# Second-choice pass of the MoE combine: an accumulating scatter into the output is replaced by first-choice results staged in DRAM, reloaded by tile and summed on VectorE

A Trainium2 kernel in raw Bass, reviewed for correctness before it was run.

## The reference

~~~python
import numpy as np
import jax
import jax.numpy as jnp
def _softmax(x, axis=-1):
    return jax.nn.softmax(x, axis=axis)
def _gelu(x):
    return jax.nn.gelu(x, approximate=True)
def _silu(x):
    return jax.nn.silu(x)
def _sigmoid(x):
    return jax.nn.sigmoid(x)
def _layernorm(x, axis=-1, eps=1e-05):
    m = jnp.mean(x, axis=axis, keepdims=True)
    v = jnp.var(x, axis=axis, keepdims=True)
    return (x - m) / jnp.sqrt(v + eps)
def _scatter_add(tgt, idx, src, axis=0):
    return tgt.at[idx].add(src)
def _segment_sum(src, seg, n):
    return jax.ops.segment_sum(src, seg, n)
kernel_name = 'mk_adj_ffn_d1_adj_r2_e6e06a'
def setup_inputs(seed: int=0):
    np.random.seed(seed)
    _w = jnp.asarray
    def _rec_inputs():
        import jax
        import jax.numpy as jnp
        _gk = jax.random.key(seed)
        x = -0.0002928 + 1 * jax.random.normal(jax.random.fold_in(_gk, 1), (128, 64, 128), jnp.float32)
        _a = jax.random.bernoulli(jax.random.fold_in(_gk, 2), 0.125, (128, 64, 64))
        _a = jnp.logical_or(_a, jnp.swapaxes(_a, -1, -2))
        _a = jnp.logical_or(_a, jnp.eye(64, dtype=bool))
        _af = _a.astype(jnp.float32)
        _af = _af * jax.random.uniform(jax.random.fold_in(_gk, 3), (128, 64, 64), jnp.float32, 0.05, 1)
        adj = _af
        return (x, adj)
    x, adj = _rec_inputs()
    def _L0_gnn_setup():
        import jax, jax.numpy as jnp
        import numpy as np
        B, N, D, H = (8, 1024, 128, 512)
        RMS_EPS = 1e-06
        def _rmsnorm(h, w, eps=RMS_EPS):
            var = jnp.mean(jnp.square(h), axis=-1, keepdims=True)
            return h * jax.lax.rsqrt(var + eps) * w
        key = jax.random.key(seed)
        ks = jax.random.split(key, 5)
        x = jax.random.normal(ks[0], (B, N, D), dtype=jnp.float32)
        adjacency = jax.random.uniform(ks[1], (B, N, N), dtype=jnp.float32)
        epsilon = jnp.zeros((), dtype=jnp.float32)
        W1 = jax.random.normal(ks[2], (D, H), dtype=jnp.float32) * (1.0 / np.sqrt(D))
        b1 = jnp.zeros((H,), dtype=jnp.float32)
        rms_weight = jnp.ones((H,), dtype=jnp.float32)
        W2 = jax.random.normal(ks[3], (H, D), dtype=jnp.float32) * (1.0 / np.sqrt(H))
        b2 = jnp.zeros((D,), dtype=jnp.float32)
        return {'x': x, 'adjacency': adjacency, 'epsilon': epsilon, 'W1': W1, 'b1': b1, 'rms_weight': rms_weight, 'W2': W2, 'b2': b2}
    _L0_gnn_all = _L0_gnn_setup()
    _L0_gnn_in = {k: v for k, v in _L0_gnn_all.items() if k in ('epsilon', 'W1', 'b1', 'rms_weight', 'W2', 'b2')}
    del _L0_gnn_all
    def _L0_ffn_setup():
        import jax, jax.numpy as jnp
        import numpy as np
        TOP_K = 2
        key = jax.random.key(seed)
        ks = jax.random.split(key, 4)
        B, L, D, H, E = (8, 2048, 128, 512, 8)
        s = 0.02
        return {'x': jax.random.normal(ks[0], (B, L, D), jnp.float32), 'Wg': jax.random.normal(ks[1], (D, E), jnp.float32) * s, 'bg': jnp.zeros((E,), jnp.float32), 'W1': jax.random.normal(ks[2], (E, D, H), jnp.float32) * s, 'b1': jnp.zeros((E, H), jnp.float32), 'W2': jax.random.normal(ks[3], (E, H, D), jnp.float32) * s, 'b2': jnp.zeros((E, D), jnp.float32)}
    _L0_ffn_all = _L0_ffn_setup()
    _L0_ffn_in = {k: v for k, v in _L0_ffn_all.items() if k in ('Wg', 'bg', 'W1', 'b1', 'W2', 'b2')}
    del _L0_ffn_all
    return {'x': x, 'adj': adj, 'L0_gnn_epsilon': _L0_gnn_in['epsilon'], 'L0_gnn_W1': _L0_gnn_in['W1'], 'L0_gnn_b1': _L0_gnn_in['b1'], 'L0_gnn_rms_weight': _L0_gnn_in['rms_weight'], 'L0_gnn_W2': _L0_gnn_in['W2'], 'L0_gnn_b2': _L0_gnn_in['b2'], 'L0_ffn_Wg': _L0_ffn_in['Wg'], 'L0_ffn_bg': _L0_ffn_in['bg'], 'L0_ffn_W1': _L0_ffn_in['W1'], 'L0_ffn_b1': _L0_ffn_in['b1'], 'L0_ffn_W2': _L0_ffn_in['W2'], 'L0_ffn_b2': _L0_ffn_in['b2']}
def reference(x, adj, L0_gnn_epsilon, L0_gnn_W1, L0_gnn_b1, L0_gnn_rms_weight, L0_gnn_W2, L0_gnn_b2, L0_ffn_Wg, L0_ffn_bg, L0_ffn_W1, L0_ffn_b1, L0_ffn_W2, L0_ffn_b2):
    import jax
    import jax.numpy as jnp
    def _L0_gnn_ref(x, adjacency, epsilon, W1, b1, rms_weight, W2, b2):
        import jax, jax.numpy as jnp
        import numpy as np
        B, N, D, H = (8, 1024, 128, 512)
        RMS_EPS = 1e-06
        def _rmsnorm(h, w, eps=RMS_EPS):
            var = jnp.mean(jnp.square(h), axis=-1, keepdims=True)
            return h * jax.lax.rsqrt(var + eps) * w
        neighbor_sum = jnp.einsum('bnm,bmd->bnd', adjacency, x)
        agg = epsilon * x + neighbor_sum
        h = jnp.einsum('bnd,dh->bnh', agg, W1) + b1
        h = jax.nn.silu(_rmsnorm(h, rms_weight))
        out = jnp.einsum('bnh,hd->bnd', h, W2) + b2
        return out
    def _L0_ffn_ref(x, Wg, bg, W1, b1, W2, b2):
        import jax, jax.numpy as jnp
        import numpy as np
        TOP_K = 2
        B, L, D = x.shape
        E = W1.shape[0]
        xf = x.reshape(-1, D)
        gate_logits = xf @ Wg + bg
        top_w, top_i = jax.lax.top_k(gate_logits, TOP_K)
        top_w = jax.nn.softmax(top_w, axis=-1)
        w_dense = jnp.sum(jax.nn.one_hot(top_i, E, dtype=xf.dtype) * top_w[..., None], axis=1)
        out = jnp.zeros_like(xf)
        for e in range(E):
            h = jax.nn.gelu(xf @ W1[e] + b1[e], approximate=False)
            out = out + w_dense[:, e:e + 1] * (h @ W2[e] + b2[e])
        return out.reshape(B, L, D)
    x = x + _L0_gnn_ref(_layernorm(x, axis=-1), adj, L0_gnn_epsilon, L0_gnn_W1, L0_gnn_b1, L0_gnn_rms_weight, L0_gnn_W2, L0_gnn_b2)
    x = x + _L0_ffn_ref(_layernorm(x, axis=-1), L0_ffn_Wg, L0_ffn_bg, L0_ffn_W1, L0_ffn_b1, L0_ffn_W2, L0_ffn_b2)
    return x
_drawn_inputs = setup_inputs
def setup_inputs(seed=0):
    import zlib
    import numpy as np
    out = dict(_drawn_inputs(seed))
    spreads = {'L0_gnn_b1': (0.0, 0.295),
     'L0_gnn_rms_weight': (1.0, 0.2),
     'L0_gnn_b2': (0.0, 0.1),
     'L0_ffn_bg': (0.0, 0.1),
     'L0_ffn_b1': (0.0, 0.566),
     'L0_ffn_b2': (0.0, 0.1)}
    factors = {}
    for name, (base, spread) in spreads.items():
        noise = np.random.default_rng([zlib.crc32(name.encode()), seed]).standard_normal(out[name].shape)
        drawn = base * np.exp(spread * noise) if base else spread * noise
        out[name] = jnp.asarray(drawn.astype(out[name].dtype))
    for name, factor in factors.items():
        out[name] = (out[name] * factor).astype(out[name].dtype)
    return out
~~~

## The kernel before

This version passed the check below.

Parts that the change does not touch are left out, as marked.

~~~python
from contextlib import ExitStack
import numpy as np
import concourse.bass as bass
from concourse import mybir
F32 = mybir.dt.float32
BF16 = mybir.dt.bfloat16
I32 = mybir.dt.int32
U32 = mybir.dt.uint32
ALU = mybir.AluOpType
ACT = mybir.ActivationFunctionType
AX = mybir.AxisListType
P = 128
JT = 4
GROUP = JT * P
SLOTS = 128
TOP_K = 2
RING = 16
BLOCKS = 4
LN_EPS = 1e-5
RMS_EPS = 1e-6
EARLY_GROUPS = 12
STATS_FROM = 5
TOKEN, WEIGHT, MEAN, RSTD, X2 = 0, 1, 3, 4, 5
WID = X2 + P
class Chain:
    def __init__(self, engine, sem):
        self.engine, self.sem, self.n = engine, sem, 0
    def link(self, instruction):
        self.n += 1
        instruction.then_inc(self.sem, 1)
        self.engine.wait_ge(self.sem, self.n)
def moe_gnn(nc, x, x_t, adj_t, epsilon, g_w1, g_b1, vectors, g_w2, g_b2, f_wg, f_bg, f_w1, f_w2, f_b2, out):
    T, D = out.shape
    H = g_w1.shape[1]
    E = f_wg.shape[1]
    NODES = 64
    C = H // P
    G = T // GROUP
    KE = TOP_K * E
    ZW = P + E
    PAY = X2 + ZW
    REGION = T + SLOTS
    DUMMY = E * REGION
    TILES = (T + E * (SLOTS - 1)) // SLOTS
    NT = TOP_K * TILES
    EARLY = (EARLY_GROUPS * GROUP - E * (SLOTS - 1)) // SLOTS
    BLOCK = 2 * C * P + C + P
    OB1, OB2, OW2 = C * P, C * P + C, C * P + C + P
    NV = vectors.shape[0]
    GRW, GB2, FB1 = 0, C, C + 1
    XT_RING, ADJ_RING = 4, 8
    AHEAD = 4
    assert EARLY >= RING + KE and D == P and C == 4 and G > 8 and SLOTS == P
    with ExitStack() as ctx:
        def sb(name, shape, dt=F32):
            return ctx.enter_context(nc.sbuf_tensor(name, shape, dt))
        def sem(name):
            return ctx.enter_context(nc.semaphore(name))
        rows = [nc.dram_tensor(f"dispatched_rows{k}", (DUMMY + SLOTS, WID), F32).ap() for k in range(TOP_K)]
        ident = sb("ident", [P, P])
        eps_ident = sb("eps_ident", [P, P])
        ones = sb("ones", [P, P])
        minus_ones = sb("minus_ones", [P, P])
        ones_bf = sb("ones_bf", [P, P], BF16)
        before = sb("before", [P, P], BF16)
        table_warm = sb("table_warm", [P, 1])
        neg_half = sb("neg_half", [P, 3 * JT])
        expert_no = sb("expert_no", [P, E])
        tile_no = sb("tile_no", [P, 1])
        region_base = sb("region_base", [P, KE])
        pad_rows = sb("pad_rows", [P, WID])
        eps_col = sb("eps_col", [P, 1])
        bg_all = sb("bg_all", [P, E])
        w1b = sb("w1b", [P, H])
        quad = sb("quad", [P, P])
# ... lines 76 to 82 left out
        experts = sb("experts", [P, E * BLOCK])
        block_w = sb("block_w", [P, BLOCKS, OW2])
        spare = block_w[:].rearrange("p b w -> p (b w)")
        w1g = spare[:, 0:H]
        b1_row = spare[0:1, H:2 * H]
        w1b_t, w2_t = (spare[:, i * H:(i + 1) * H].rearrange("p (c d) -> p c d", c=C) for i in (3, 4))
        xs = sb("xs", [P, G * JT, P])
        xs_t = sb("xs_t", [P, XT_RING, GROUP])
        adj_in = sb("adj_in", [P, ADJ_RING, JT, NODES])
# ... lines 92 to 105 left out
        hidden = sb("hidden", [P, C, GROUP])
        payload = sb("payload", [P, G * JT, PAY])
        scaled = sb("scaled", [P, JT, E])
        logits = sb("logits", [P, JT, E])
        top_vals = sb("top_vals", [P, JT, 8])
        top_idx = sb("top_idx", [P, JT, 8], U32)
        top_no = sb("top_no", [P, JT, TOP_K])
        gap = sb("gap", [P, G * JT])
        half_tanh = sb("half_tanh", [P, G * JT])
        chosen = sb("chosen", [P, 2, JT * KE], BF16)
        next_row = sb("next_row", [P, KE])
        row_cand = sb("row_cand", [P, JT, KE])
        row_f = sb("row_f", [P, JT * TOP_K])
        row_idx = sb("row_idx", [P, G, JT * TOP_K], I32)
        region_end = sb("region_end", [P, KE], I32)
        count_i = sb("count_i", [P, KE], I32)
        tiles_i = sb("tiles_i", [P, KE], I32)
        tiles_f = sb("tiles_f", [P, KE])
        zeros_e = sb("zeros_e", [P, E])
# ... lines 125 to 127 left out
        taken_step = sb("taken_step", [P, E])
        first_row = sb("first_row", [P, TOP_K])
        skip = sb("skip", [P, KE])
        passed = sb("passed", [P, KE])
        skipped = sb("skipped", [P, KE])
        tile_expert = sb("tile_expert", [P, TOP_K])
        tile_row = sb("tile_row", [P, TOP_K])
        over = sb("over", [P, TOP_K])
        early_expert = sb("early_expert", [P, 1], I32)
        early_row = sb("early_row", [P, 1], I32)
        expert_tab = sb("expert_tab", [P, TOP_K], I32)
        row_tab = sb("row_tab", [P, TOP_K], I32)
        slot_rows = sb("slot_rows", [P, RING, WID])
        slot_n = sb("slot_n", [P, AHEAD + 1, P])
        slot_t = sb("slot_t", [P, 2, SLOTS])
        gelu_t = sb("gelu_t", [P, 2, C, SLOTS])
        y_bias = sb("y_bias", [P, 2, P])
        y_out = sb("y_out", [P, RING, P])
        ps = ctx.enter_context(nc.psum_tensor("ps", [P, 8, 512], F32))
        H_BANKS, X2_BANK, AGG_BANK, QR_BANK, SM_BANK = 3, 3, 5, 6, 7
        MS, PR, TO = 0, 64, 192
        LAST_GATE, LAST_RANKS, LAST_FIRSTS = 9, 9, 11
        SECONDS_FROM = 3
        SECONDS_LEFT = 3 * (G + 1 - SECONDS_FROM)
        TURN_BANK, Y_BANK, FH_BANKS = 5, X2_BANK, 3
        x_loaded = [sem(f"x_loaded{g}") for g in range(G)]
        adj_loaded = [sem(f"adj_loaded{g}") for g in range(G)]
        xt_loaded = [sem(f"xt_loaded{g}") for g in range(G)]
        w1_loaded = sem("w1_loaded")
        b1_loaded = sem("b1_loaded")
        eps_loaded = sem("eps_loaded")
        gate_loaded = sem("gate_loaded")
        w2_loaded = sem("w2_loaded")
        experts_loaded = sem("experts_loaded")
# ... lines 162 to 201 left out
        ends_ready = sem("ends_ready")
        padded = sem("padded")
        early_table_ready = sem("early_table_ready")
        tables_ready = sem("tables_ready")
        slots_loaded = [sem(f"slots_loaded{r}") for r in range(RING)]
        slots_normed = sem("slots_normed")
        slots_turned = sem("slots_turned")
        slots_copied = sem("slots_copied")
        block_ready = sem("block_ready")
        fh_done = sem("fh_done")
        gelu_ready = sem("gelu_ready")
        y_done = sem("y_done")
        y_chain = sem("y_chain")
        y_ready = sem("y_ready")
        added = [sem(f"added{r}") for r in range(RING)]
        def q_bank(g):
            return 1 if g == 1 else QR_BANK
        def live(g):
            return 0 <= g < G
        def after(engine, semaphore, value):
            if value >= 1:
                engine.wait_ge(semaphore, value)
        def cols(g):
            return slice(g * JT, (g + 1) * JT)
        def mean_sq_of(g):
            return powers_in[:, g - 1, 0, :] if g else mean_sq0[:]
        def rrms_of(g, j):
            return powers[:, g - 1, 0, j:j + 1] if g else rrms0[:, j:j + 1]
        def expert_of(engine, i):
            if i < EARLY:
                place = early_expert[i:i + 1, 0:1]
            elif i < TILES:
                place = expert_tab[i - EARLY:i - EARLY + 1, 0:1]
            else:
                place = expert_tab[i - TILES:i - TILES + 1, 1:2]
            return engine.value_load(place, min_val=0, max_val=(E - 1) * BLOCK)
        def row_of(engine, i):
            if i < EARLY:
                place = early_row[i:i + 1, 0:1]
            elif i < TILES:
                place = row_tab[i - EARLY:i - EARLY + 1, 0:1]
            else:
                place = row_tab[i - TILES:i - TILES + 1, 1:2]
            return engine.value_load(place, min_val=0, max_val=DUMMY)
        block = ctx.enter_context(nc.Block())
        @block.sync
        def _(sp):
            def load_x(g):
                sp.dma_start(xs[:, cols(g), :], x[:, cols(g), :]).then_inc(x_loaded[g], 16)
            def load_adj(g):
                sp.dma_start(adj_in[:, g % ADJ_RING, :, :], adj_t[:, cols(g), :]).then_inc(adj_loaded[g], 16)
            def load_xt(g):
                sp.dma_start(xs_t[:, g % XT_RING, :],
                             x_t[:, g * GROUP:(g + 1) * GROUP]).then_inc(xt_loaded[g], 16)
            load_x(0)
            load_adj(0)
            sp.wait_ge(x_loaded[0], 16)
            for g in range(1, G):
                load_x(g)
# ... lines 261 to 264 left out
            for e in range(E):
                blk = experts[:, e * BLOCK:(e + 1) * BLOCK]
                sp.dma_start(blk[:, 0:H], f_w1[e]).then_inc(experts_loaded, 16)
                sp.dma_start(blk[:, OW2:BLOCK].rearrange("p (c d) -> p c d", c=C),
                             f_w2[e].rearrange("(c p) d -> p c d", p=P)).then_inc(experts_loaded, 16)
                sp.dma_start(blk[:, OB2:OB2 + P],
                             f_b2[e:e + 1, :].to_broadcast([P, P])).then_inc(experts_loaded, 16)
            for g in range(XT_RING, G):
                if g + XT_RING < G:
                    sp.wait_ge(adj_ready, g + XT_RING - ADJ_RING + 1)
                    load_adj(g + XT_RING)
                sp.wait_ge(l2_done, g - XT_RING + 1)
                load_xt(g)
            sp.wait_ge(pool_consts, 5)
            for k in range(TOP_K):
                sp.dma_start(rows[k][DUMMY:DUMMY + SLOTS, :], pad_rows[:]).then_inc(padded, 16)
            def pad(g):
                end = sp.value_load(region_end[0:1, g:g + 1], min_val=0, max_val=DUMMY - SLOTS)
                sp.dma_start(rows[g // E][bass.ds(end, SLOTS), :], pad_rows[:]).then_inc(padded, 16)
            def load_slots(i):
                r = i % RING
                if i >= RING:
                    sp.wait_ge(added[r], 16 * (i // RING))
                first = row_of(sp, i)
                sp.dma_start(slot_rows[:, r, :],
                             rows[i // TILES][bass.ds(first, SLOTS), :]).then_inc(slots_loaded[r], 16)
            sp.wait_ge(early_table_ready, 1)
            sp.wait_ge(early_dispatched, 16 * JT * EARLY_GROUPS)
            for i in range(RING):
                if i < 4:
                    sp.wait_ge((h_done, h_done, prefix_done, l2_done)[i],
                               (C * (G - 2) + 1, C * (G - 1), G - 2, G - 1)[i])
                elif i < 6:
                    sp.wait_ge(h_done, (C * (G - 1) + 1, C * G)[i - 4])
                else:
                    sp.wait_ge(slots_normed, i - 5)
                load_slots(i)
            for i in range(RING, EARLY):
                load_slots(i)
                if i == EARLY - 2 * E:
                    sp.wait_ge(ends_ready, 1)
                if i >= EARLY - 2 * E and i % 2 == 0:
                    pad((i - (EARLY - 2 * E)) // 2)
            sp.wait_ge(tables_ready, 1)
            sp.wait_ge(padded, 16 * (E + TOP_K))
            sp.wait_ge(late_dispatched, 16 * JT * (G - EARLY_GROUPS))
            for i in range(EARLY, TILES):
                load_slots(i)
                if i % 3 == 0 and (i - EARLY) // 3 < E:
                    pad(E + (i - EARLY) // 3)
            sp.wait_ge(padded, 16 * (KE + TOP_K))
            sp.wait_ge(second_dispatched, 16 * JT * G)
            for i in range(TILES, NT):
                load_slots(i)
            for r in range(RING):
                sp.wait_ge(added[r], 16 * len(range(r, NT, RING)))
        @block.gpsimd
        def _(pool):
            pool.memset(ident[:], 0.0).then_inc(pool_consts, 1)
            pool.memset(ones[:], 1.0)
            pool.memset(minus_ones[:], -1.0)
            pool.memset(neg_half[:], -0.5)
            pool.wait_ge(pool_consts, 1)
            pool.affine_select(out=ident[:], in_=ident[:], compare_op=ALU.not_equal, fill=1.0,
                               base=0, pattern=[[-1, P]], channel_multiplier=1).then_inc(pool_consts, 1)
            pool.memset(before[:], 0.0).then_inc(pool_consts, 1)
            pool.memset(ones_bf[:], 1.0)
            pool.memset(pad_rows[:], 0.0)
            pool.iota(expert_no[:], [[1, E]], base=0, channel_multiplier=0,
                      allow_small_or_imprecise_dtypes=True)
# ... lines 335 to 337 left out
            def pow_ln1(g):
                pool.wait_ge(var1_ready, g + 1)
                pool.tensor_tensor(rstd1[:, cols(g)], var1[:, cols(g)], neg_half[:, 0:JT],
                                   ALU.pow).then_inc(rstd1_ready, 1)
            def pow_rms0():
                pool.wait_ge(ms_ready, 1)
                pool.tensor_tensor(rrms0[:], mean_sq0[:], neg_half[:, 0:JT], ALU.pow).then_inc(rrms_ready, 1)
            def pow_step(s):
                first = 0 if live(s + 1) else 1
                last = 1 if s == 0 else 3 if live(s + STATS_FROM - 1) else 2
                if first == 0:
                    pool.wait_ge(ms_ready, s + 2)
                if last > 1:
                    pool.wait_ge(var2_ready, s)
                if last > 2:
                    pool.wait_ge(var1_ready, s + STATS_FROM)
                pool.tensor_tensor(powers[:, s, first:last, :], powers_in[:, s, first:last, :],
                                   neg_half[:, 0:(last - first) * JT].rearrange("p (a j) -> p a j", j=JT),
                                   ALU.pow).then_inc(powers_ready, 1)
            def dispatch(g, j, k):
                if k == 1:
                    signal = second_dispatched
                else:
                    signal = early_dispatched if g < EARLY_GROUPS else late_dispatched
                pool.wait_ge(rows_ready, g + 1)
                pool.wait_ge(rstd_stored, g + 1)
                pool.indirect_dma_start(
                    rows[k], bass.IndirectOffsetOnAxis(row_idx[:, g, j * TOP_K + k:j * TOP_K + k + 1], 0),
                    payload[:, g * JT + j, 0:WID], None).then_inc(signal, 16)
            def second(n):
                dispatch(n // JT, n % JT, 1)
            def write_tile(i):
                r = i % RING
                pool.wait_ge(y_ready, i + 1)
                token = bass.IndirectOffsetOnAxis(slot_rows[:, r, TOKEN:TOKEN + 1].bitcast(I32), 0)
                if i < TILES:
                    pool.indirect_dma_start(out, token, y_out[:, r, :], None, bounds_check=T - 1,
                                            oob_is_err=False).then_inc(added[r], 16)
                else:
                    pool.indirect_dma_start(out, token, y_out[:, r, :], None, bounds_check=T - 1,
                                            oob_is_err=False, compute_op=ALU.add).then_inc(added[r], 16)
            def wait_written(i):
                pool.wait_ge(added[i % RING], 16 * (i // RING + 1))
            pow_ln1(0)
            pow_ln1(1)
            pool.iota(tile_no[:], [[1, 1]], base=0, channel_multiplier=1,
                      allow_small_or_imprecise_dtypes=True)
            pool.memset(pad_rows[:, TOKEN:TOKEN + 1].bitcast(I32), T)
            pool.iota(payload[:, :, TOKEN].bitcast(I32), [[P, G * JT]], base=0,
                      channel_multiplier=1).then_inc(pool_consts, 1)
            pow_rms0()
            pow_step(0)
            pow_ln1(2)
            pow_ln1(3)
            pow_ln1(4)
            for s in range(1, G + 1):
                if s < G:
                    pow_step(s)
                if live(s - 2):
                    dispatch(s - 2, 0, 0)
                    dispatch(s - 2, 1, 0)
                if s >= SECONDS_FROM:
                    second(3 * (s - SECONDS_FROM))
                if s == G:
                    pow_step(s)
                if live(s - 2):
                    dispatch(s - 2, 2, 0)
                    dispatch(s - 2, 3, 0)
                if s >= SECONDS_FROM:
                    second(3 * (s - SECONDS_FROM) + 1)
                    second(3 * (s - SECONDS_FROM) + 2)
            for i in range(NT):
                if LAST_FIRSTS <= i < LAST_FIRSTS + JT:
                    dispatch(G - 1, i - LAST_FIRSTS, 0)
                n = SECONDS_LEFT + (i - 1) // 5 * 2 + (i % 5 == 3)
                if i % 5 in (1, 3) and n < G * JT:
                    second(n)
                if TILES - 8 <= i < TILES - 1:
                    wait_written(2 * i - TILES)
                    wait_written(2 * i - TILES + 1)
                if i == TILES:
                    wait_written(TILES - 2)
                    wait_written(TILES - 1)
                write_tile(i)
        @block.tensor
        def _(pe):
            def bank(b, first, width):
                return ps[:, b, first:first + width]
            def busy(count):
                for _ in range(count):
                    pe.matmul(bank(QR_BANK, 0, P), ones[:], ones[:], start=True, stop=True)
            def setup_w1_t():
                pe.wait_ge(setup_dve, 1)
                for c in range(C):
                    mm = pe.transpose(bank(1, c * P, P), w1b[:, c * P:(c + 1) * P], ident[:])
                mm.then_inc(setup_pe, 1)
            def setup_quad():
                pe.wait_ge(setup_act, 1)
# ... lines 436 to 456 left out
            def aggregate(g):
                pe.wait_ge(xn_ready, g + 1)
                pe.wait_ge(adj_ready, g + 1)
                after(pe, agg_copied, g)
                for j in range(JT):
                    mm = pe.matmul(bank(AGG_BANK, j * P, P), xn[:, g % 3, j, :], adj_blocks[:, g % 4, j, :],
# ... lines 463 to 505 left out
            def prefix(g):
# ... lines 507 to 509 left out
                W = JT * KE
# ... lines 511 to 522 left out
            pe.wait_ge(w1_loaded, 16)
            pe.matmul(bank(0, 0, H), minus_ones[:], w1g, start=False, stop=True).then_inc(setup_pe, 1)
            busy(2)
            aggregate(0)
# ... lines 527 to 582 left out
            def layer2(i):
# ... lines 584 to 590 left out
                for c in range(C):
                    mm = pe.matmul(bank(Y_BANK + i % 2, 0, P), gelu_t[:, i % 2, c, :],
                                   experts[:, bass.ds(at + (OW2 + c * P), P)],
                                   start=(c == 0), stop=(c == C - 1))
                mm.then_inc(y_done, 1)
            pe.wait_ge(early_table_ready, 1)
            turn(0)
# ... lines 598 to 608 left out
        def _(act):
# ... lines 610 to 622 left out
            def turn_w1():
                act.wait_ge(setup_pe, 2)
                act.copy(spare[:, 3 * H:4 * H], ps[:, 1, :]).then_inc(setup_act, 1)
                act.wait_ge(setup_pe, 3)
                act.activation(quad[:], ps[:, 2, 0:P], ACT.Copy, scale=1.0 / H).then_inc(setup_act, 1)
            def turn_w2():
                act.wait_ge(setup_pe, 6)
                act.copy(spare[:, 4 * H:5 * H], ps[:, 3, :]).then_inc(setup_act, 1)
            def silu(s, c):
                act.wait_ge(h_done, C * s + c + 1)
# ... lines 633 to 636 left out
            def tanh(g):
                act.wait_ge(gap_ready, g + 1)
                act.wait_ge(powers_ready, g + 2)
                act.copy(payload[:, cols(g), RSTD], powers[:, g + 1, 1, :]).then_inc(rstd_stored, 1)
                act.activation(half_tanh[:, cols(g)], gap[:, cols(g)], ACT.Tanh, scale=0.5).then_inc(tanh_ready, 1)
            def copy_agg(g):
                act.wait_ge(agg_done, g + 1)
# ... lines 644 to 662 left out
            def copy_slots(i):
                act.wait_ge(slots_turned, i + 1)
                after(act, fh_done, 2 * (i - 1))
                act.copy(slot_t[:, i % 2, :], ps[:, TURN_BANK + i % 2, 0:SLOTS]).then_inc(slots_copied, 1)
            def gelu(i):
                after(act, y_done, i - 1)
                for c in range(C):
                    act.wait_ge(fh_done, 2 * i + c // 2 + 1)
                    act.activation(gelu_t[:, i % 2, c, :],
                                   ps[:, (2 * i + c // 2) % FH_BANKS, c % 2 * SLOTS:(c % 2 + 1) * SLOTS], ACT.Gelu,
                                   bias=block_w[:, i % BLOCKS, OB1 + c:OB1 + c + 1]).then_inc(gelu_ready, 1)
            copy_slots(0)
            for i in range(NT):
# ... lines 676 to 681 left out
        def _(dve):
# ... lines 683 to 687 left out
            def stats1_of(g):
# ... lines 689 to 695 left out
                var = var1[:, cols(g)] if g < STATS_FROM else powers_in[:, g - STATS_FROM + 1, 2, :]
                dve.tensor_scalar(var, mv1[:, cols(g), 1], LN_EPS, None, ALU.add).then_inc(var1_ready, 1)
            def norm1(g):
                if g < STATS_FROM:
# ... lines 700 to 719 left out
            def product(g):
                dve.wait_ge(q_done, g + 1)
                after(dve, ms_done, g)
                dve.tensor_tensor(prod[:], agg[:, g % 3, :], ps[:, q_bank(g), :], ALU.mult).then_inc(prod_ready, 1)
            def mean_square(g):
                dve.wait_ge(ms_done, g + 1)
                dve.tensor_scalar(mean_sq_of(g), ps[:, SM_BANK, MS:MS + JT], RMS_EPS, RMS_EPS,
                                  ALU.add, ALU.max).then_inc(ms_ready, 1)
            def scale_agg(g):
                dve.wait_ge(spread_done, g + 1)
                after(dve, h_done, C * (g - 1))
                dve.tensor_tensor(agg_r[:, g % 2, :], agg[:, g % 3, :], ps[:, QR_BANK, :],
                                  ALU.mult).then_inc(agg_r_ready, 1)
            def take_x2(g):
                dve.wait_ge(l2_done, g + 1)
# ... lines 735 to 745 left out
            def moments2_of(g):
# ... lines 747 to 749 left out
                ln2.link(m)
                dve.tensor_scalar(powers_in[:, g + 1, 1, :], mine[:, :, RSTD], LN_EPS, None,
                                  ALU.add).then_inc(var2_ready, 1)
            def gate_scores(g):
                dve.wait_ge(powers_ready, g + 2)
                rstd2 = powers[:, g + 1, 1, :].rearrange("p (j a) -> p j a", a=1)
                gate.link(dve.tensor_tensor(scaled[:], payload[:, cols(g), X2 + P:PAY],
                                            rstd2.to_broadcast([P, JT, E]), ALU.mult))
                gate.link(dve.tensor_tensor(logits[:], scaled[:],
                                            bg_all[:].rearrange("p (a e) -> p a e", a=1).to_broadcast([P, JT, E]),
                                            ALU.add))
            def gate_top(g):
                for j in range(JT):
# ... lines 763 to 768 left out
            def gate_choice(g):
                dve.tensor_tensor(gap[:, cols(g)], top_vals[:, :, 0], top_vals[:, :, 1],
                                  ALU.subtract).then_inc(gap_ready, 1)
                gate.link(dve.tensor_copy(top_no[:], top_idx[:, :, 0:TOP_K]))
                after(dve, prefix_done, g - 1)
                for k in range(TOP_K):
                    m = dve.tensor_tensor(
                        chosen[:, g % 2, :].rearrange("p (j k e) -> p j k e", j=JT, k=TOP_K)[:, :, k, :],
                        top_no[:, :, k:k + 1].to_broadcast([P, JT, E]),
                        expert_no[:].rearrange("p (a e) -> p a e", a=1).to_broadcast([P, JT, E]),
                        ALU.is_equal)
                m.then_inc(chosen_ready, 1)
            def rank_rows(g):
                dve.wait_ge(prefix_done, g + 1)
                ranks.link(dve.tensor_tensor(
                    row_cand[:], ps[:, SM_BANK, PR:PR + JT * KE].rearrange("p (j g) -> p j g", j=JT),
                    next_row[:].rearrange("p (a g) -> p a g", a=1).to_broadcast([P, JT, KE]), ALU.add))
                dve.tensor_tensor(next_row[:], next_row[:], ps[:, SM_BANK, TO:TO + KE],
                                  ALU.add).then_inc(prefix_used, 1)
                ranks.link(dve.tensor_tensor(
                    row_cand[:], row_cand[:], chosen[:, g % 2, :].rearrange("p (j g) -> p j g", j=JT), ALU.mult))
            def place_rows(g):
                ranks.link(dve.tensor_reduce(
                    row_f[:], row_cand[:].rearrange("p j (k e) -> p (j k) e", k=TOP_K), AX.X, ALU.add))
                dve.wait_ge(tanh_ready, g + 1)
                for k in range(TOP_K):
                    dve.tensor_scalar(payload[:, cols(g), WEIGHT + k], half_tanh[:, cols(g)], 0.5 - k, 0.5,
                                      ALU.mult, ALU.add)
                dve.tensor_copy(row_idx[:, g, :], row_f[:]).then_inc(rows_ready, 1)
            def setup_w1():
                dve.wait_ge(setup_pe, 1)
                setup.link(dve.scalar_tensor_tensor(w1b[:], ps[:, 0, :], 1.0 / D, w1g, ALU.mult, ALU.add))
            def setup_wg():
                dve.wait_ge(gate_loaded, 32)
                dve.wait_ge(setup_pe, 4)
                setup.link(dve.scalar_tensor_tensor(ident_wg[:, P:ZW], ps[:, 4, 0:E], -1.0 / D, wg[:],
                                                    ALU.mult, ALU.add))
                setup.link(dve.tensor_copy(ident_wg[:, 0:P], ident[:]))
                dve.wait_ge(setup_pe, 5)
                setup.link(dve.tensor_copy(vec_cols[:], ps[:, 3, 0:NV]))
                setup.link(dve.tensor_copy(b2_rows[:], vec_cols[:, GB2:GB2 + 1].to_broadcast([P, P])))
            def setup_rows():
                for k in range(TOP_K):
                    dve.tensor_scalar(region_base[:, k * E:(k + 1) * E], expert_no[:], float(REGION),
                                      None, ALU.mult)
                    m = dve.tensor_scalar(next_row[:, k * E:(k + 1) * E], expert_no[:], float(REGION),
                                          None, ALU.mult)
                setup.link(m)
            def setup_w2():
                dve.wait_ge(w2_loaded, 48)
                dve.wait_ge(setup_pe, 7)
                setup.link(dve.tensor_copy(w2e[:, :, P:ZW], ps[:, 4, 0:C * E].rearrange("p (c e) -> p c e", c=C)))
                setup.link(dve.tensor_copy(b2_all[:, P:ZW], ps[:, 4, C * E:(C + 1) * E]))
            tables = Chain(dve, table_chain)
            def early_table_1():
# ... lines 824 to 826 left out
                tables.link(dve.tensor_tensor(count_i[:, 0:E], next_row[:, 0:E], region_base[:, 0:E], ALU.subtract))
                tables.link(dve.tensor_scalar(tiles_i[:, 0:E], count_i[:, 0:E], SLOTS.bit_length() - 1, None,
                                              ALU.logical_shift_right))
                tables.link(dve.tensor_copy(full, tiles_i[:, 0:E]))
                dve.tensor_scalar(skip[:, 0:E], full, -float(SLOTS), float(REGION), ALU.mult, ALU.add)
                tables.link(dve.tensor_tensor_scan(cum, full, zeros_e[:], 0.0, ALU.add, ALU.add))
                dve.tensor_scalar(taken_cum[:], cum, float(EARLY), None, ALU.min)
                tables.link(dve.tensor_scalar(passed[:, 0:E], cum, tile_no[:, 0:1], None, ALU.is_le))
                dve.tensor_reduce(tile_expert[:, 0:1], passed[:, 0:E], AX.X, ALU.add)
                dve.tensor_copy(taken[:, 0:1], taken_cum[:, 0:1])
                dve.tensor_tensor(taken[:, 1:E], taken_cum[:, 1:E], taken_cum[:, 0:E - 1], ALU.subtract)
                tables.link(dve.tensor_tensor(skipped[:, 0:E], passed[:, 0:E], skip[:, 0:E], ALU.mult))
            def early_table_2():
                dve.tensor_reduce(tile_row[:, 0:1], skipped[:, 0:E], AX.X, ALU.add)
                dve.memset(taken_step[:], 0.0)
                dve.tensor_scalar(first_row[:, 1:2], tile_no[:], float(SLOTS), None, ALU.mult)
                tables.link(dve.tensor_scalar(early_expert[:], tile_expert[:, 0:1], float(E - 1), float(BLOCK),
                                              ALU.min, ALU.mult))
# ... lines 845 to 880 left out
            def last_tables_5():
                tables.link(dve.tensor_tensor(tile_row[:], tile_row[:], first_row[:], ALU.add))
                tables.link(dve.tensor_tensor(tile_row[:], tile_row[:], over[:], ALU.add))
                tables.link(dve.tensor_scalar(expert_tab[:], tile_expert[:], float(E - 1), float(BLOCK),
                                              ALU.min, ALU.mult))
                dve.tensor_scalar(row_tab[:], tile_row[:], float(DUMMY), None, ALU.min).then_inc(tables_ready, 1)
            def copy_block(i, at):
                after(dve, y_done, i - BLOCKS + 1)
                dve.tensor_copy(block_w[:, i % BLOCKS, :], experts[:, bass.ds(at, OW2)]).then_inc(block_ready, 1)
            def norm_slots(i):
                dve.wait_ge(slots_loaded[i % RING], 16 * (i // RING + 1))
                after(dve, slots_turned, i - AHEAD)
                row = slot_rows[:, i % RING, :]
                dve.tensor_scalar(slot_n[:, i % (AHEAD + 1), :], row[:, X2:WID], row[:, MEAN:MEAN + 1], row[:, RSTD:RSTD + 1],
                                  ALU.subtract, ALU.mult).then_inc(slots_normed, 1)
            clear = Chain(dve, clear_chain)
            clear.link(dve.memset(adj_blocks[:], 0.0))
# ... lines 898 to 953 left out
                    product(s + 2)
                if s == G - 2:
                    first_at = expert_of(dve, 0)
                    second_at = expert_of(dve, 1)
                    third_at = expert_of(dve, 2)
                    copy_block(0, first_at)
                if s == G - 1:
                    copy_block(1, second_at)
                    norm_slots(2)
                    norm_slots(3)
                    copy_block(2, third_at)
                if live(s - 1):
                    rank_rows(s - 1)
                    place_rows(s - 1)
            def finish(i):
                r, k = i % RING, i // TILES
                dve.wait_ge(y_done, i + 1)
                dve.tensor_tensor(y_bias[:, i % 2, :], ps[:, Y_BANK + i % 2, 0:P],
                                  block_w[:, i % BLOCKS, OB2:OB2 + P], ALU.add).then_inc(y_chain, 1)
                dve.wait_ge(y_chain, i + 1)
                after(dve, added[r], 16 * (i // RING))
                row = slot_rows[:, r, :]
                weight = row[:, WEIGHT + k:WEIGHT + k + 1]
                if k == 0:
                    m = dve.scalar_tensor_tensor(y_out[:, r, :], y_bias[:, i % 2, :], weight, row[:, X2:WID],
                                                 ALU.mult, ALU.add)
                else:
                    m = dve.tensor_scalar(y_out[:, r, :], y_bias[:, i % 2, :], weight, None, ALU.mult)
                m.then_inc(y_ready, 1)
            take_x2(G - 1)
            at = expert_of(dve, 3)
            for i in range(NT):
                if i + AHEAD < NT:
                    norm_slots(i + AHEAD)
                if i + 3 < NT:
                    copy_block(i + 3, at)
                if i + 4 == EARLY:
                    dve.wait_ge(tables_ready, 1)
                if i + 4 < NT:
                    at = expert_of(dve, i + 4)
                finish(i)
                if i == 0:
                    stats2_of(G - 1)
                if i == 1:
                    moments2_of(G - 1)
                if i == 3:
                    gate_scores(G - 1)
                if i == 4:
                    gate_top(G - 1)
                if i == 5:
                    gate_index(G - 1)
                if i == 6:
                    gate_choice(G - 1)
                if i == LAST_RANKS - 1:
                    rank_rows(G - 1)
                if i == LAST_RANKS:
# ... lines 1010 to 1022 left out
_IN = ["x", "x_t", "adj_t", "epsilon", "g_w1", "g_b1", "vectors", "g_w2", "g_b2", "f_wg", "f_bg", "f_w1", "f_w2",
       "f_b2"]
def kernel(x, adj, L0_gnn_epsilon, L0_gnn_W1, L0_gnn_b1, L0_gnn_rms_weight, L0_gnn_W2, L0_gnn_b2,
# ... lines 1026 to 1028 left out
    B, N, D = x.shape
    E = L0_ffn_Wg.shape[1]
# ... lines 1031 to 1049 left out
    for name in _IN:
        a = np.ascontiguousarray(given[name])
        arrays[f"in_{name}"] = a
        args.append(nc.dram_tensor(f"in_{name}", a.shape, mybir.dt.from_np(a.dtype), kind="ExternalInput").ap())
    out = nc.dram_tensor("out_y", (B * N, D), F32, kind="ExternalOutput").ap()
# ... lines 1055 to 1058 left out
~~~

## The change

The change removes the accumulating indirect DMA into `out` and the Pool waits that kept it behind the first pass. Each token now carries a `PLACE` field, its row in the second-choice dispatch, and the first pass scatters its weighted result to `first_results` at that row. The second pass loads those results as contiguous 128-row tiles that line up with its own slots, adds them on VectorE and writes each output row once. The opening second-pass tiles are closed a few trips late, so that the reload can overlap other work.

~~~diff
--- before.py
+++ after.py
@@ -19,9 +19,9 @@
 LN_EPS = 1e-5
 RMS_EPS = 1e-6
 EARLY_GROUPS = 12
 STATS_FROM = 5
-TOKEN, WEIGHT, MEAN, RSTD, X2 = 0, 1, 3, 4, 5
+TOKEN, PLACE, WEIGHT, MEAN, RSTD, X2 = 0, 1, 2, 4, 5, 6
 WID = X2 + P
 class Chain:
     def __init__(self, engine, sem):
         self.engine, self.sem, self.n = engine, sem, 0
@@ -56,8 +56,9 @@
             return ctx.enter_context(nc.sbuf_tensor(name, shape, dt))
         def sem(name):
             return ctx.enter_context(nc.semaphore(name))
         rows = [nc.dram_tensor(f"dispatched_rows{k}", (DUMMY + SLOTS, WID), F32).ap() for k in range(TOP_K)]
+        first_results = nc.dram_tensor("first_results", (DUMMY + SLOTS, P), F32).ap()
         ident = sb("ident", [P, P])
         eps_ident = sb("eps_ident", [P, P])
         ones = sb("ones", [P, P])
         minus_ones = sb("minus_ones", [P, P])
@@ -142,8 +143,9 @@
         slot_t = sb("slot_t", [P, 2, SLOTS])
         gelu_t = sb("gelu_t", [P, 2, C, SLOTS])
         y_bias = sb("y_bias", [P, 2, P])
         y_out = sb("y_out", [P, RING, P])
+        prior = xs[:, 0:RING, :]
         ps = ctx.enter_context(nc.psum_tensor("ps", [P, 8, 512], F32))
         H_BANKS, X2_BANK, AGG_BANK, QR_BANK, SM_BANK = 3, 3, 5, 6, 7
         MS, PR, TO = 0, 64, 192
         LAST_GATE, LAST_RANKS, LAST_FIRSTS = 9, 9, 11
@@ -213,8 +215,9 @@
         y_done = sem("y_done")
         y_chain = sem("y_chain")
         y_ready = sem("y_ready")
         added = [sem(f"added{r}") for r in range(RING)]
+        prior_loaded = [sem(f"prior_loaded{r}") for r in range(RING)]
         def q_bank(g):
             return 1 if g == 1 else QR_BANK
         def live(g):
             return 0 <= g < G
@@ -287,8 +290,12 @@
                     sp.wait_ge(added[r], 16 * (i // RING))
                 first = row_of(sp, i)
                 sp.dma_start(slot_rows[:, r, :],
                              rows[i // TILES][bass.ds(first, SLOTS), :]).then_inc(slots_loaded[r], 16)
+                return first
+            def load_prior(i, first):
+                q = (i - TILES) % RING
+                sp.dma_start(prior[:, q, :], first_results[bass.ds(first, SLOTS), :]).then_inc(prior_loaded[q], 16)
             sp.wait_ge(early_table_ready, 1)
             sp.wait_ge(early_dispatched, 16 * JT * EARLY_GROUPS)
             for i in range(RING):
                 if i < 4:
@@ -313,10 +320,13 @@
                 if i % 3 == 0 and (i - EARLY) // 3 < E:
                     pad(E + (i - EARLY) // 3)
             sp.wait_ge(padded, 16 * (KE + TOP_K))
             sp.wait_ge(second_dispatched, 16 * JT * G)
-            for i in range(TILES, NT):
-                load_slots(i)
+            firsts = [load_slots(i) for i in range(TILES, TILES + RING)]
+            for i in range(TILES, TILES + RING):
+                load_prior(i, firsts[i - TILES])
+            for i in range(TILES + RING, NT):
+                load_prior(i, load_slots(i))
             for r in range(RING):
                 sp.wait_ge(added[r], 16 * len(range(r, NT, RING)))
         @block.gpsimd
         def _(pool):
@@ -368,22 +378,21 @@
                 dispatch(n // JT, n % JT, 1)
             def write_tile(i):
                 r = i % RING
                 pool.wait_ge(y_ready, i + 1)
-                token = bass.IndirectOffsetOnAxis(slot_rows[:, r, TOKEN:TOKEN + 1].bitcast(I32), 0)
                 if i < TILES:
+                    place = bass.IndirectOffsetOnAxis(slot_rows[:, r, PLACE:PLACE + 1].bitcast(I32), 0)
+                    pool.indirect_dma_start(first_results, place, y_out[:, r, :], None, bounds_check=DUMMY - 1,
+                                            oob_is_err=False).then_inc(added[r], 16)
+                else:
+                    token = bass.IndirectOffsetOnAxis(slot_rows[:, r, TOKEN:TOKEN + 1].bitcast(I32), 0)
                     pool.indirect_dma_start(out, token, y_out[:, r, :], None, bounds_check=T - 1,
                                             oob_is_err=False).then_inc(added[r], 16)
-                else:
-                    pool.indirect_dma_start(out, token, y_out[:, r, :], None, bounds_check=T - 1,
-                                            oob_is_err=False, compute_op=ALU.add).then_inc(added[r], 16)
-            def wait_written(i):
-                pool.wait_ge(added[i % RING], 16 * (i // RING + 1))
             pow_ln1(0)
             pow_ln1(1)
             pool.iota(tile_no[:], [[1, 1]], base=0, channel_multiplier=1,
                       allow_small_or_imprecise_dtypes=True)
-            pool.memset(pad_rows[:, TOKEN:TOKEN + 1].bitcast(I32), T)
+            pool.memset(pad_rows[:, TOKEN:PLACE + 1].bitcast(I32), DUMMY)
             pool.iota(payload[:, :, TOKEN].bitcast(I32), [[P, G * JT]], base=0,
                       channel_multiplier=1).then_inc(pool_consts, 1)
             pow_rms0()
             pow_step(0)
@@ -411,14 +420,8 @@
                     dispatch(G - 1, i - LAST_FIRSTS, 0)
                 n = SECONDS_LEFT + (i - 1) // 5 * 2 + (i % 5 == 3)
                 if i % 5 in (1, 3) and n < G * JT:
                     second(n)
-                if TILES - 8 <= i < TILES - 1:
-                    wait_written(2 * i - TILES)
-                    wait_written(2 * i - TILES + 1)
-                if i == TILES:
-                    wait_written(TILES - 2)
-                    wait_written(TILES - 1)
                 write_tile(i)
         @block.tensor
         def _(pe):
             def bank(b, first, width):
@@ -793,8 +796,10 @@
                 dve.wait_ge(tanh_ready, g + 1)
                 for k in range(TOP_K):
                     dve.tensor_scalar(payload[:, cols(g), WEIGHT + k], half_tanh[:, cols(g)], 0.5 - k, 0.5,
                                       ALU.mult, ALU.add)
+                dve.tensor_copy(payload[:, cols(g), PLACE].bitcast(I32),
+                                row_f[:].rearrange("p (j k) -> p j k", k=TOP_K)[:, :, 1])
                 dve.tensor_copy(row_idx[:, g, :], row_f[:]).then_inc(rows_ready, 1)
             def setup_w1():
                 dve.wait_ge(setup_pe, 1)
                 setup.link(dve.scalar_tensor_tensor(w1b[:], ps[:, 0, :], 1.0 / D, w1g, ALU.mult, ALU.add))
@@ -965,22 +970,30 @@
                 if live(s - 1):
                     rank_rows(s - 1)
                     place_rows(s - 1)
             def finish(i):
-                r, k = i % RING, i // TILES
+                r = i % RING
                 dve.wait_ge(y_done, i + 1)
                 dve.tensor_tensor(y_bias[:, i % 2, :], ps[:, Y_BANK + i % 2, 0:P],
                                   block_w[:, i % BLOCKS, OB2:OB2 + P], ALU.add).then_inc(y_chain, 1)
                 dve.wait_ge(y_chain, i + 1)
                 after(dve, added[r], 16 * (i // RING))
                 row = slot_rows[:, r, :]
-                weight = row[:, WEIGHT + k:WEIGHT + k + 1]
-                if k == 0:
-                    m = dve.scalar_tensor_tensor(y_out[:, r, :], y_bias[:, i % 2, :], weight, row[:, X2:WID],
-                                                 ALU.mult, ALU.add)
-                else:
-                    m = dve.tensor_scalar(y_out[:, r, :], y_bias[:, i % 2, :], weight, None, ALU.mult)
-                m.then_inc(y_ready, 1)
+                dve.scalar_tensor_tensor(y_out[:, r, :], y_bias[:, i % 2, :], row[:, WEIGHT:WEIGHT + 1],
+                                         row[:, X2:WID], ALU.mult, ALU.add).then_inc(y_ready, 1)
+            def take_second(i):
+                r = i % RING
+                dve.wait_ge(y_done, i + 1)
+                after(dve, added[r], 16 * (i // RING))
+                dve.tensor_tensor(y_out[:, r, :], ps[:, Y_BANK + i % 2, 0:P],
+                                  block_w[:, i % BLOCKS, OB2:OB2 + P], ALU.add).then_inc(y_chain, 1)
+            def close_second(i):
+                r, q = i % RING, (i - TILES) % RING
+                dve.wait_ge(y_chain, i + 1)
+                dve.wait_ge(prior_loaded[q], 16 * ((i - TILES) // RING + 1))
+                dve.scalar_tensor_tensor(y_out[:, r, :], y_out[:, r, :],
+                                         slot_rows[:, r, WEIGHT + 1:WEIGHT + 2], prior[:, q, :],
+                                         ALU.mult, ALU.add).then_inc(y_ready, 1)
             take_x2(G - 1)
             at = expert_of(dve, 3)
             for i in range(NT):
                 if i + AHEAD < NT:
@@ -990,9 +1003,19 @@
                 if i + 4 == EARLY:
                     dve.wait_ge(tables_ready, 1)
                 if i + 4 < NT:
                     at = expert_of(dve, i + 4)
-                finish(i)
+                if i < TILES:
+                    finish(i)
+                else:
+                    take_second(i)
+                if i == TILES + 3:
+                    close_second(TILES)
+                if TILES + 4 <= i < TILES + 7:
+                    close_second(2 * i - TILES - 7)
+                    close_second(2 * i - TILES - 6)
+                if i >= TILES + 7:
+                    close_second(i)
                 if i == 0:
                     stats2_of(G - 1)
                 if i == 1:
                     moments2_of(G - 1)
~~~

## The check

The check is the build for the chip, then a run in the instruction-level simulator with its race detector on. The run must end, and the outputs must be finite and agree with the reference within bounds. The ways it can end:

A. it passes
B. a data race: two accesses to the same memory (SBUF, PSUM or DRAM) that nothing orders, a PSUM bank conflict among them
C. a semaphore race: a wait that different increments can meet, or an increment or clear that is not ordered with a wait and can change what the wait sees
D. deadlock or hang: instructions wait on each other for ever, whether the build finds the cycle, the simulator stops, or the run times out
E. NaN or inf turns up in an output or on the way
F. wrong values: finite, but they differ from the reference by more than the check allows
G. a read of memory that was never written or still holds another tile's data, or an access out of bounds
H. the build refuses the kernel: no space, an operand or instruction that the hardware rules do not allow, or a check of the builder such as low-precision accumulation
I. the chip stops the program with an error

## The review, before the run

Sizes: T=8192, E=8, G=16, REGION=8320, DUMMY=66560, TILES=71, NT=142, EARLY=40.

**Contents of `first_results` (least trust).** The only writer is `pool.indirect_dma_start(first_results, place, ..., bounds_check=DUMMY - 1, oob_is_err=False)`. Real tokens have unique places, one for each second-choice row.
- Pad rows get `pool.memset(pad_rows[:, TOKEN:PLACE + 1].bitcast(I32), DUMMY)`, so their writes are dropped.
- `pad(g)` and the DUMMY store fill `rows[k]` only; nothing fills `first_results`.
- `load_prior` reads `first_results[bass.ds(first, SLOTS), :]`, always 128 rows. An expert whose second-choice count is not a multiple of 128 has a last tile that runs past its final written row.
- There are at most 71 tiles and usually about 68, so surplus tiles get `first = DUMMY` through `row_tab`. They read rows DUMMY..DUMMY+127, none of which was ever written.

The simulator holds NaN in those rows. `close_second` computes `y_out * weight + prior`, so NaN in `prior` would make the pad partitions of `y_out` NaN.
The values stay in their own partitions, because no matmul consumes `prior`. The final scatter drops them, since token 66560 exceeds `bounds_check=T - 1`.
`out` itself should therefore be finite and correct. The run survives only if NaN in scratch data is tolerated. The old version kept every pad row finite.

**Order of `first_results` writes and reads.** `firsts = [load_slots(i) ...]` for i=71..86 waits `added[r] >= 16*(i//16)`. For r=7..15 that is 64, and for r=0..6 it is 80. Together these cover all 71 first-pass tiles before the first `load_prior`. Safe.

**`prior` aliasing `xs[:, 0:RING, :]`.** These are the x rows of groups 0..3. SP has already waited for `second_dispatched` at 16·64, which follows `rows_ready` for every group, long after those inputs are used. From i=87, `load_slots(i)` waits for tile i−16 to be written, hence for `close_second(i-16)`, before `prior[q]` is overwritten. Safe.

**Semaphore counts.** Closings run 71 at trip 74, then 72–73, 74–75, 76–77, then one per trip from 78. That is in order and once each, so `y_ready` still matches `write_tile`. `y_chain` still rises once per tile. `prior_loaded[q]` expects 16 per use. Safe.

**Deadlock.** At trip 74 DVE waits for prior 71, which needs SP through slot 86 and so tile 70 written. Tile 70 finished four trips earlier. `load_slots(87)` needs tile 71, closed at trip 74, while `norm_slots(87)` comes at trip 83. The PE guard on the Y bank is not shown. A wait on `y_chain` works; a wait on `y_ready` would lock at trip 73.

**`block_w` reuse.** `take_second(71)` reads `block_w[:, 3, OB2...]` and `copy_block(75)` rewrites that slot next trip with no `y_chain` wait between. This is a write after a read, both on VectorE in order. The Trainium skill's VectorE page warns about same-engine read-after-write, which here is guarded by `y_chain` in `close_second`. Small risk.

**`y_out` and `slot_rows`.** `take_second` waits on `added[r]` for tile i−16, and slot reloads wait on the same semaphore. Safe.

**Layout and dtype.** PLACE=1, WEIGHT=2–3, MEAN=4, RSTD=5, X2=6 do not overlap. `row_f` viewed as `(j k)` at k=1 is the second-choice row. It is below 2^24, so the int32 conversion is exact. The copy precedes the `rows_ready` increment and follows the linked reduction. Safe.

**Build.** Payload grows by 256 bytes and slot rows by 64 bytes per partition; `prior` adds none. Sixteen SP row values stay live at once, so register pressure is a slight risk.

**Output.** Each token is written once with `prior + w1*(y+b2)`. The sum is algebraically unchanged.

Chances: A 26, B 4, C 1, D 3, E 38, F 2, G 22, H 4, I 0.

Forecast: E

## The result

The version failed with a data race.

~~~text
RaceCondition: Single-core race (core 0)
WRITE(block_w) without proper synchronization with prior op READ(block_w) which is DVE instruction #1162, but this WRITE is only synchronized with DVE instructions through #1158.
Prior Instruction I-17684 : DVE TensorTensor wait:S[added7]>=64 out=[dt.float32@y_out_set+896:[[2048, 128], [1, 128]]] in=[dt.float32@ps_set+2048:[[4096, 128], [1, 128]], dt.float32@block_w_set+2448:[[2576, 128], [1, 128]]] op=AluOpType.add  update:S[y_chain]++1
Current Instruction I-17689 : DVE TensorCopy out=[dt.float32@block_w_set+1932:[[2576, 128], [1, 644]]] in=[dt.float32@experts_set:R[DVE_tmp_17692][[9248, 128], [1, 644]]]  update:S[block_ready]++1
~~~

## The repair

A later version passed the same check. Against the failing version:

~~~diff
--- before.py
+++ after.py
@@ -275,21 +275,24 @@
             for g in range(XT_RING, G):
                 if g + XT_RING < G:
                     sp.wait_ge(adj_ready, g + XT_RING - ADJ_RING + 1)
                     load_adj(g + XT_RING)
                 sp.wait_ge(l2_done, g - XT_RING + 1)
                 load_xt(g)
             sp.wait_ge(pool_consts, 5)
             for k in range(TOP_K):
                 sp.dma_start(rows[k][DUMMY:DUMMY + SLOTS, :], pad_rows[:]).then_inc(padded, 16)
+            sp.dma_start(first_results[DUMMY:DUMMY + SLOTS, :], pad_rows[:, X2:WID]).then_inc(padded, 16)
             def pad(g):
                 end = sp.value_load(region_end[0:1, g:g + 1], min_val=0, max_val=DUMMY - SLOTS)
                 sp.dma_start(rows[g // E][bass.ds(end, SLOTS), :], pad_rows[:]).then_inc(padded, 16)
+                if g >= E:
+                    sp.dma_start(first_results[bass.ds(end, SLOTS), :], pad_rows[:, X2:WID]).then_inc(padded, 16)
             def load_slots(i):
                 r = i % RING
                 if i >= RING:
                     sp.wait_ge(added[r], 16 * (i // RING))
                 first = row_of(sp, i)
                 sp.dma_start(slot_rows[:, r, :],
                              rows[i // TILES][bass.ds(first, SLOTS), :]).then_inc(slots_loaded[r], 16)
                 return first
             def load_prior(i, first):
@@ -307,25 +310,25 @@
                     sp.wait_ge(slots_normed, i - 5)
                 load_slots(i)
             for i in range(RING, EARLY):
                 load_slots(i)
                 if i == EARLY - 2 * E:
                     sp.wait_ge(ends_ready, 1)
                 if i >= EARLY - 2 * E and i % 2 == 0:
                     pad((i - (EARLY - 2 * E)) // 2)
             sp.wait_ge(tables_ready, 1)
-            sp.wait_ge(padded, 16 * (E + TOP_K))
+            sp.wait_ge(padded, 16 * (E + TOP_K + 1))
             sp.wait_ge(late_dispatched, 16 * JT * (G - EARLY_GROUPS))
             for i in range(EARLY, TILES):
                 load_slots(i)
                 if i % 3 == 0 and (i - EARLY) // 3 < E:
                     pad(E + (i - EARLY) // 3)
-            sp.wait_ge(padded, 16 * (KE + TOP_K))
+            sp.wait_ge(padded, 16 * (KE + E + TOP_K + 1))
             sp.wait_ge(second_dispatched, 16 * JT * G)
             firsts = [load_slots(i) for i in range(TILES, TILES + RING)]
             for i in range(TILES, TILES + RING):
                 load_prior(i, firsts[i - TILES])
             for i in range(TILES + RING, NT):
                 load_prior(i, load_slots(i))
             for r in range(RING):
                 sp.wait_ge(added[r], 16 * len(range(r, NT, RING)))
         @block.gpsimd
@@ -992,18 +995,20 @@
                 dve.wait_ge(prior_loaded[q], 16 * ((i - TILES) // RING + 1))
                 dve.scalar_tensor_tensor(y_out[:, r, :], y_out[:, r, :],
                                          slot_rows[:, r, WEIGHT + 1:WEIGHT + 2], prior[:, q, :],
                                          ALU.mult, ALU.add).then_inc(y_ready, 1)
             take_x2(G - 1)
             at = expert_of(dve, 3)
             for i in range(NT):
                 if i + AHEAD < NT:
                     norm_slots(i + AHEAD)
+                if TILES < i < TILES + 8:
+                    dve.wait_ge(y_chain, i)
                 if i + 3 < NT:
                     copy_block(i + 3, at)
                 if i + 4 == EARLY:
                     dve.wait_ge(tables_ready, 1)
                 if i + 4 < NT:
                     at = expert_of(dve, i + 4)
                 if i < TILES:
                     finish(i)
                 else:
~~~

## Which parts matter

Each of these was run through the same check:

- the repair without its part at lines 322 to 322 (from `sp.wait_ge(padded, 16 * (KE + TOP_K))`) of the failing version: passed the check
- only the part of the repair at lines 284 to 284 (from `def pad(g):`) of the failing version: failed with a semaphore race ("SemaphoreRace: SP (I-867) waits for semaphore $195 padded >= 160, which can be met by SP (I-628) (incremented it to 96), SP (I-672) (incremented it to 112), SP (I-716) (incremented it to 128), SP (I-760) (incremented it to 144), SP (I-804) (incremented it to 160) and also by SP (I-672) (incremented it to 112), SP (I-716) (incremented it to 128), SP (I-760) (incremented it to 144), SP (I-804) (incremented it to 160), SP (I-848) (incremented it to 176): on hardware the wait may pass after either.")
- only the part of the repair at lines 316 to 316 (from `sp.wait_ge(padded, 16 * (E + TOP_K))`) of the failing version: deadlocked ("DeadlockException: Deadlock detected! / simulate(): machine quiescent with 5 timeline(s) still parked — deadlock: /   core 0 I-13409: parked on SemWait { wait: SyncWait { sync_type: semaphore, id: 215, ant_name: Some("slots_turned"), wait_mode: sem_ge_imm, wait_value: Some(41), wait_reg: None }, receive_overhead_ns: 4 }")
- only the part of the repair at lines 322 to 322 (from `sp.wait_ge(padded, 16 * (KE + TOP_K))`) of the failing version: deadlocked ("DeadlockException: Deadlock detected! / simulate(): machine quiescent with 5 timeline(s) still parked — deadlock: /   core 0 I-13781: parked on SemWait { wait: SyncWait { sync_type: semaphore, id: 215, ant_name: Some("slots_turned"), wait_mode: sem_ge_imm, wait_value: Some(72), wait_reg: None }, receive_overhead_ns: 4 }")
- only the part of the repair at lines 1001 to 1001 (from `if i + 3 < NT:`) of the failing version: produced NaN or inf ("NonfiniteError: first_results has 10368 nan elements, 63.28125%")
- the repair without its part at lines 284 to 284 (from `def pad(g):`) of the failing version: deadlocked ("DeadlockException: Deadlock detected! / simulate(): machine quiescent with 5 timeline(s) still parked — deadlock: /   core 0 I-13449: parked on SemWait { wait: SyncWait { sync_type: semaphore, id: 215, ant_name: Some("slots_turned"), wait_mode: sem_ge_imm, wait_value: Some(41), wait_reg: None }, receive_overhead_ns: 4 }")

## Why

**The operands fix the trip.** `OW2` is C·P + C + P = 512 + 4 + 128 = 644 and `OB2` is 516.
- The reader takes `block_w_set+2448`, which is 3·644 + 516: the bias part of slot 3.
- It writes `y_out_set+896` = 7·128, so r = 7. It reads `ps_set+2048`, which is bank 4, so i is odd.
- Its wait `S[added7]>=64` is 16·(i // 16) with i // 16 = 4. So i = 71 = `TILES`: this is `take_second(71)`.
- The writer fills `block_w_set+1932` = 3·644, all 644 words of slot 3. The first `copy_block` after that read with (i+3) % 4 = 3 is `copy_block(75)`, in trip 72.

**Why nothing orders them.** At trip i, `copy_block(i + 3, at)` overwrites the slot whose bias tile i−1 read one trip earlier. The old `finish` followed that read with `dve.wait_ge(y_chain, i + 1)`, so VectorE saw the read complete in its own trip. `take_second` increments `y_chain` but does not wait. The wait moved to `close_second`, whose first call is at trip 74.

Between the read and the write, VectorE waits on `slots_loaded[12]`, on `slots_turned` ≥ 72 and on `y_done` ≥ 72. None of these depends on `take_second(71)` completing.

The report says VectorE is synchronised only through #1158. Counting datapath instructions fits: the add of `finish(70)`, covered by `y_chain` ≥ 71, is #1158. Then come its second operation, `norm_slots(75)`, `copy_block(74)`, and the read, #1162. This numbering is an inference.

**The repair.** `if TILES < i < TILES + 8: dve.wait_ge(y_chain, i)` stands before `copy_block(i + 3, at)` in trips 72 to 78. `y_chain` ≥ i means that tiles 0 to i−1 have finished their bias read, which is the missing edge. It cures the race rather than hiding it.

From trip 78, `close_second(i)` waits for `y_chain` ≥ i + 1 in the same trip, which covers trip 79 onward. Trip 78 was already covered by `close_second(77)`, so its wait is redundant.

With this part alone the race is no longer reported and the run ends at a second fault: `first_results has 10368 nan elements, 63.28125%`. That is 81 of the 128 rows of one tile never written.

**The other lines.** The stores of `pad_rows[:, X2:WID]` into `first_results` fill those rows and have nothing to do with the race. The `padded` counts follow from them.
- With only the line-284 part, the early increments total 16·11 = 176 against a wait for 160, hence the semaphore race.
- In code order, SP's wait for 176 stands before `load_slots(40)`, and only 160 has been issued when that part is missing. SP waits for an increment nobody gives, and the one parked wait that the report prints is `slots_turned` ≥ 41, which needs tile 40.
- With only the line-322 part, SP waits for 16·27 = 432 before `load_slots(71)`, with 288 issued. The parked wait that the report prints is `slots_turned` ≥ 72, which needs tile 71.

**Not settled.** The repair passed with the last `padded` wait left at 288, although 432 increments are issued by then. What orders the remaining stores in that run is not shown. The repair without its `y_chain` wait, and the repair without the stores in `pad(g)`, are not among the runs printed. Which tile held the 81 rows is not shown.

## On a chip

Harm from the race is not shown. The Trainium skill's page "VectorE: DVE Perf Modes" measures stale data for an unguarded read after a write on VectorE, and one intervening instruction removed it; it measures no write after a read, and here the code puts `norm_slots(76)` between the two. What the unwritten rows hold on a chip is not shown, but by the code they stay in pad partitions whose final scatter is dropped.

## The review in hindsight

The review found the place and chose another letter. Under `block_w` reuse it named `take_second(71)`, slot 3, `copy_block(75)` in the next trip and "no `y_chain` wait between". It then closed the point with "both on VectorE in order" and "Small risk", and gave B 4.

The unchecked assumption was that program order on one engine satisfies a race detector for a write after a read. The diff gave reason to check it. The old `finish` waited on `y_chain` right after reading `block_w`, and that wait moved three trips later for tile 71. Listing the waits VectorE passes before `copy_block(75)` would have shown that none depends on that read.

The reason for E was sound: `first_results` was read where nothing had written it, and the run with only the `y_chain` wait ended in NaN in `first_results`. The review did not ask which fault comes first. The unordered write is at trip 72, while the first `load_prior` waits until all first-pass tiles are written and sixteen slot loads are issued. The checks on `xs` reuse, closing order and PLACE layout are consistent with the passing repair.

## What to carry to other kernels

When a completion wait is moved later to gain overlap, list every buffer it protected, including those the waited instruction only read. For each one, find the next conflicting access (the next writer of what was read, the next reader or writer of what was written) and the wait before it that now proves the instruction finished. In this run the detector did not accept same-engine program order for a write after a read. When a new DRAM staging buffer is loaded in whole tiles, fill its tails and dummy rows, check that a wait orders those stores before the loads, and recount every wait on the semaphore those extra stores increment.
